# A change to a kernel

A Trainium2 kernel in raw Bass. Each change is traced through the code before it is run; then its result is given, and at the end why.

## The inputs

From the reference program:

~~~python
kernel_name = 'mk_adaln_d1_jaxref_r8_5b7c06'
~~~

The reference program's inputs, by name, type and shape:

~~~text
L0_attn_u: float32 [32, 256, 128]
L0_attn_pre_norm_w: float32 [128]
L0_attn_in_proj_w: float32 [384, 128]
L0_attn_short_w: float32 [384, 1, 3]
L0_attn_short_b: float32 [384]
L0_attn_log_poles: float32 [128, 16, 1]
L0_attn_residues: float32 [128, 16]
L0_attn_D_skip: float32 [128]
L0_attn_out_proj_w: float32 [128, 128]
L0_attn_post_norm_w: float32 [128]
L0_attn_l1_w: float32 [336, 128]
L0_attn_l2_w: float32 [336, 128]
L0_attn_l3_w: float32 [128, 336]
L0_ffn_gate_w: float32 [2, 128]
L0_ffn_w1: float32 [2, 128, 512]
L0_ffn_b1: float32 [2, 512]
L0_ffn_w2: float32 [2, 512, 128]
L0_ffn_b2: float32 [2, 128]
L0_ffn_sw1: float32 [128, 512]
L0_ffn_sb1: float32 [512]
L0_ffn_sw2: float32 [512, 128]
L0_ffn_sb2: float32 [128]
L0_c: float32 [32, 128]
L0_wmod: float32 [128, 768]
~~~

## The kernel

This version passes the check below. Parts that the changes do not touch are left out, as marked.

~~~python
from contextlib import ExitStack
import concourse.bass as bass
from concourse import mybir
F32 = mybir.dt.float32
F32R = mybir.dt.float32r
BF16 = mybir.dt.bfloat16
ALU = mybir.AluOpType
ACT = mybir.ActivationFunctionType
ds = bass.ds
P = 128
LN_EPS = 1e-5
RMS_EPS = 1e-6
TILES = 4
GT = TILES * P
def pack_columns(widths):
    at, out = 0, {}
    for name, w in widths:
        out[name] = (at, at + w)
        at += w
    return out, at
def setup_columns(batch, poles, length):
    return pack_columns([("cT", batch), ("residues", poles), ("log_poles", poles), ("d_skip", 1),
                         ("short_w", 9), ("short_b", 3), ("pre_w", 1), ("post_w", 1), ("gate", 2),
                         ("ident", P), ("time", length)])
def weight_columns(hidden):
    return pack_columns([("out", P), ("up_b", 3 * hidden // P)])
def split_columns(ff, hidden):
    return pack_columns([("l1", ff), ("l2", ff), ("up", 3 * hidden), ("gate", P)])
def adaln_block(nc, x, setup, wmod, win, weights, downs, raw, l3w, rows, out, batch, length, poles, ff, hidden):
    TOK = batch * length
    NG = TOK // GT
    NT = TOK // P
    SEQ = GT // length
    FFC = 3
    FW = ff // FFC
    HC = hidden // P
    UP = 3 * hidden // P
    CG = 8
    NCG = P // CG
    PARTS = 3
    REG = PARTS * CG * NT
    HW = 3 * P
    SLOTS = 5
    EARLY = SLOTS - 1
    HALF = CG // 2
    LAST = NCG - 1
    assert length == 2 * P and SEQ == 2 and ff % FFC == 0 and FW <= P and NCG % SLOTS == 1
    sc, setup_w = setup_columns(batch, poles, length)
    wc, weights_w = weight_columns(hidden)
    fc, split_w = split_columns(ff, hidden)
    raw_w = split_w - P
    MOD = 7
    RING = 4
    with ExitStack() as ctx:
        def sb(name, shape, dt=F32):
            return ctx.enter_context(nc.sbuf_tensor(name, shape, dt))
        def sem(name):
            return ctx.enter_context(nc.semaphore(name))
        bank = [ctx.enter_context(nc.psum_tensor(f"bank{i}", [P, 512], F32)) for i in range(8)]
        filt_dram = nc.dram_tensor("filter_parts", [P, PARTS * HW], BF16)
        mod_dram = nc.dram_tensor("modulation", [batch, 5 * P], F32)
# ... lines 62 to 67 left out
        x2T = sb("x2T", [P, TOK])
        xv = sb("xv", [P, NCG * REG], BF16)
        y_all = xv[:, :].bitcast(F32)
        half_w = HALF * PARTS * 2 * P
        stats = sb("stats", [P, TILES * 6])
        mv = sb("mv", [P, TILES * 2])
# ... lines 74 to 80 left out
        with ExitStack() as early:
            def sb1(name, width, dt=F32):
                return early.enter_context(nc.sbuf_tensor(name, [P, width], dt))
            toep_early = sb1("toep_early", EARLY * 2 * half_w, BF16)
            with ExitStack() as phase1_only:
                def sb0(name, width, dt=F32):
                    return phase1_only.enter_context(nc.sbuf_tensor(name, [P, width], dt))
# ... lines 88 to 105 left out
        def C(name):
            return cst[:, sc[name][0]:sc[name][1]]
        def W(name):
            return w_sb[:, wc[name][0]:wc[name][1]]
# ... lines 110 to 128 left out
        xvT_s trx xv1_s rest_s xv2_s rest_free
        conv_mm y_act y_dve
        yc_s trY yx_s up_mm up_act up_dve outp y2_s sumsq2 meps2 rms2 znorm_s trZ zT_hi zT_lo l3_mm xu_g xu_s ag_s xn_s
        gT_mm gT_s wd_hi wd_lo lo_dve lo_pool down_s ffoT_s trO g_now_s
        bn2 mvar2 veps2 rstd2_s cent2_s h2_s trH h2T_hi h2T_lo router x1_s x0_s fin
        xin_in mod3_in stored""".split()
        S = {n: sem(n) for n in names}
        toep_in = [sem(f"toep_in{i}") for i in range(2 * SLOTS)]
        passed = {str(e.engine): sem(f"passed{i}") for i, e in enumerate((nc.scalar, nc.vector, nc.gpsimd))}
        def toeplitz_half(i):
            t, at = (toep_early, i) if i < 2 * EARLY else (toep_late, i - 2 * EARLY)
            return t[:, at * half_w:(at + 1) * half_w]
        block = ctx.enter_context(nc.Block())
        x_tok = x.rearrange("(t p) c -> p t c", p=P)
        xin3 = xin[:, :].rearrange("p (t c) -> p t c", c=P)
        out_tok = out.rearrange("(t p) c -> p t c", p=P)
        res3 = res[:, :].rearrange("p (t c) -> p t c", c=P)
        def hold(engine, name, value):
            engine.wait_ge(S[name], value)
            engine.sem_inc(passed[str(engine.engine)], 1)
        def tok(s, j):
            return res[:, ds(s * GT + j * P, P)]
        def group(s):
            return res[:, ds(s * GT, GT)]
        def by_channel(ap):
            return ap.rearrange("p (j g c) -> p g c j", j=TILES, c=CG)
        def packed(ap):
            return ap.rearrange("p (g c j) -> p g c j", j=TILES, c=CG)
        def xv_part(n, s):
            v = xv[:, :].rearrange("p (g q) -> p g q", q=REG)[:, :, n * CG * NT:(n + 1) * CG * NT]
            return v.rearrange("p g (c t) -> p g c t", t=NT)[:, :, :, ds(s * TILES, TILES)]
        def y_group(s):
            v = y_all.rearrange("p (g q) -> p g q", q=REG // 2)[:, :, 0:CG * NT]
            return v.rearrange("p g (c t) -> p g c t", t=NT)[:, :, :, ds(s * TILES, TILES)]
        def mod_rows(first, count, s):
            v = mod_dram.ap()[ds(s * SEQ, SEQ), first * P:(first + count) * P]
            return bass.AP(tensor=v.tensor, offset=v.offset, ap=[[0, P]] + [list(d) for d in v.ap])
        def mod_tile(t, row, rows, b):
            at = (b * rows + row) * P
            return t[:, at:at + P]
        def per_sequence(t, row, rows):
            v = t[:, :].rearrange("p (b r c) -> p b r c", b=SEQ, r=rows)[:, :, row:row + 1, :]
            return v.to_broadcast([P, SEQ, TILES // SEQ, P])
        def tiles(ap):
            return ap.rearrange("p (b q c) -> p b q c", b=SEQ, c=P)
        def phase1(engine, step, setup_part=None):
            for s in range(P1_LAG):
                step(s, s % 2)
                if setup_part:
                    setup_part(s)
            with engine.Fori(P1_LAG // 2, NG // 2) as h:
                step(h * 2, 0, True)
                step(h * 2 + 1, 1, True)
            for s in range(NG, NG + P1_LAG):
                step(s, s % 2)
        def split_by_dve(g):
            return isinstance(g, int) and g >= NG - 2
        def split_rest(engine, g):
            engine.wait_ge(S["rest_s"], g + 2)
            engine.tensor_copy(xv_part(1, g), packed(rest[:, :])).then_inc(S["xv2_s"], 1)
            engine.wait_ge(S["xv2_s"], g + 1)
            engine.tensor_tensor(xv_part(2, g), packed(rest[:, :]), xv_part(1, g), ALU.subtract).then_inc(S["rest_free"], 1)
        def z_bank(n, odd_step, lag):
            return bank[(1, 5)[(odd_step + lag) % 2] + n]
        def has(s, g_lag, loop):
            return loop or 0 <= s - g_lag < NG
        def phase3(engine, step):
            step(0, True, False)
            step(1, True, True)
            with engine.Fori(2, NG) as s:
                step(s, True, True, done=True)
            step(NG, False, True, done=True)
        CB = bank[3:8]
        Y_ACT, Y_DVE = (SLOTS + 1) // 2, SLOTS // 2
        def all_y(engine):
            engine.wait_ge(S["y_act"], NCG // SLOTS * Y_ACT + 2)
            engine.wait_ge(S["y_dve"], NCG // SLOTS * Y_DVE + 1)
        def copy_y(engine, s):
            engine.tensor_copy(by_channel(yc[:, :]), y_group(s)).then_inc(S["yc_s"], 1)
        BEFORE = 7
        MLP = 2 * FFC
        KS = UP + MLP
        UB = bank[4:8]
        L3B = (bank[0], bank[2])
        SQT = TILES // SEQ
        DVE_FULL = (1, 2, 3, 4, 5)
        LO_POOL = (9,)
        def ffn_place(k):
            return k if k < BEFORE else k + MLP
        FFN_PLACES = [ffn_place(k) for k in range(UP)]
        MLP_PLACES = [BEFORE + j for j in range(MLP)]
        ALL = sorted(FFN_PLACES + MLP_PLACES)
        BY_ACT = set(FFN_PLACES + MLP_PLACES[0::2])
        BY_DVE = set([ffn_place(k) for k in DVE_FULL] + MLP_PLACES[1::2])
        def places(s):
            if isinstance(s, int) and s == 0:
                return MLP_PLACES
            return FFN_PLACES if isinstance(s, int) and s == NG else ALL
        def count(kind, s, q):
            here = sum(1 for i in places(s) if i in kind and i <= q)
            if isinstance(s, int) and s == 0:
                return here
            return sum(1 for i in MLP_PLACES if i in kind) + (s - 1) * len(kind) + here
        def filled(s, q):
            return count(set(ALL), s, q)
        def same_bank_before(s, q):
            here = [i for i in places(s) if i < q and i % 4 == q % 4]
            if here:
                return s, here[-1]
            if isinstance(s, int) and s == 0:
                return None
            return s - 1, [i for i in places(s - 1) if i % 4 == q % 4][-1]
        def slot_used(s, k):
            return (s - 1) * UP + k - RING + 1
        LO_DVE = [k for k in range(UP) if k not in LO_POOL]
        def ring(t, k):
            return t[:, (k % RING) * GT:(k % RING + 1) * GT]
        def low_of_hidden(engine, s, k):
            engine.wait_ge(S["up_act"], count(BY_ACT, s, ffn_place(k)))
            engine.tensor_tensor(ring(hid_lo, k), ring(hid, k), ring(hid_hi, k).bitcast(F32),
                                 ALU.subtract).then_inc(S["lo_pool" if k in LO_POOL else "lo_dve"], 1)
        @block.sync
        def _(sp):
            def row_copies(dst, first, count, partitions):
                src = bass.AP(tensor=rows.tensor, offset=first * P, ap=[[0, partitions], [1, count * P]])
                sp.dma_start(dst, src).then_inc(S["rows_in"], 16)
            sp.dma_start(cst[:, :], setup[:, 0:setup_w - length]).then_inc(S["setup_in"], 16)
            sp.dma_start(wmod_sb, wmod).then_inc(S["wmod_in"], 16)
            sp.dma_start(time, setup[:, setup_w - length:]).then_inc(S["time_in"], 16)
            row_copies(bias2, 0, 3, batch)
            row_copies(taps_row, 3, 6, P)
            sp.dma_start(win_sb, win).then_inc(S["win_in"], 16)
            sp.dma_start(res3[:, 0:P1_LAG * TILES, :], x_tok[:, 0:P1_LAG * TILES, :]).then_inc(S["x_in0"], 16)
            sp.dma_start(raw_sb, raw).then_inc(S["raw_in"], 16)
            sp.wait_ge(S["mod01_ready"], 1)
            sp.dma_start(mod_dram.ap()[:, 0:2 * P], mod_sb[:, 0:2 * P]).then_inc(S["mod01_out"], 16)
            sp.wait_ge(S["mod01_out"], 16)
            sp.dma_start(mod1[:, :], mod_rows(0, 2, 0)).then_inc(S["mod1_in"], 16)
            sp.wait_ge(S["mod_ready"], 1)
            sp.dma_start(mod_dram.ap()[:, 2 * P:], mod_sb[:, 2 * P:5 * P]).then_inc(S["mod_out"], 16)
            def load_x(first, end, done):
                tiles_of = slice(first * TILES, end * TILES)
                sp.dma_start(res3[:, tiles_of, :], x_tok[:, tiles_of, :]).then_inc(S[done], 16)
            def load_mod1(s):
                sp.wait_ge(S["h_s"], s)
                sp.dma_start(mod1[:, :], mod_rows(0, 2, s)).then_inc(S["mod1_in"], 16)
# ... lines 275 to 283 left out
            sp.wait_ge(S["filt_out"], 16)
            def load_toeplitz(cg, slot, half):
                src = filt_dram.ap()[ds(cg * CG + half * HALF, HALF), 0:1]
                rows = bass.AP(tensor=src.tensor, offset=src.offset, ap=[[1, P], [HW, HALF * PARTS], [1, 2 * P]])
                dst = toeplitz_half(2 * slot + half).rearrange("p (r k) -> p r k", k=2 * P)
                sp.dma_start(dst, rows).then_inc(toep_in[2 * slot + half], 16)
            for slot in range(EARLY):
                load_mod1(P1_LAG + slot)
                for h in range(2):
                    load_toeplitz(slot, slot, h)
            with sp.Fori(P1_LAG + EARLY, NG) as s:
                load_mod1(s)
            sp.wait_ge(S["zx2_s"], NG)
            sp.wait_ge(S["xvT_s"], NG)
            for h in range(2):
                load_toeplitz(EARLY, EARLY, h)
            def refill(r, slot):
                for h in range(2):
                    sp.wait_ge(S["conv_mm"], ((r - 1) * SLOTS + slot) * 2 + h + 1)
                    load_toeplitz(r * SLOTS + slot, slot, h)
            with sp.Fori(1, NCG // SLOTS) as r:
                for slot in range(SLOTS):
                    refill(r, slot)
            refill(NCG // SLOTS, 0)
            sp.wait_ge(S["conv_mm"], 2 * LAST)
            sp.dma_start(down_raw, downs).then_inc(S["down_in"], 16)
            sp.dma_start(xin3, x_tok[:, 0:TILES, :]).then_inc(S["xin_in"], 16)
            sp.dma_start(mod3[:, :], mod_rows(2, 3, 0)).then_inc(S["mod3_in"], 16)
            def load(s):
                sp.wait_ge(S["xn_s"], SEQ * (s + 1))
                sp.dma_start(xin3, x_tok[:, ds((s + 1) * TILES, TILES), :]).then_inc(S["xin_in"], 16)
                sp.wait_ge(S["h2_s"], s + 1)
                sp.dma_start(mod3[:, :], mod_rows(2, 3, s + 1)).then_inc(S["mod3_in"], 16)
            def store(g):
                sp.wait_ge(S["fin"], g + 1)
                sp.dma_start(out_tok[:, ds(g * TILES, TILES), :], res3[:, ds(g * TILES, TILES), :]).then_inc(S["stored"], 16)
            load(0)
            load(1)
            with sp.Fori(2, NG - 1) as s:
                store(s - 2)
                load(s)
            for g in range(NG - 3, NG):
                store(g)
            sp.wait_ge(S["stored"], 16 * NG)
        @block.scalar
        def _(act):
            act.wait_ge(S["setup_in"], 16)
            act.activation(silu_c[:, :], C("cT"), ACT.Silu).then_inc(S["silu"], 1)
            act.wait_ge(S["time_in"], 16)
            for n in range(poles):
                lp = C("log_poles")[:, n:n + 1]
                act.activation(decay[n], time, ACT.Exp, scale=lp).then_inc(S["decay_done"], 1)
            act.wait_ge(S["raw_in"], 16)
            l12, ups = slice(0, 2 * ff), slice(2 * ff, raw_w)
            act.activation(w_hi[:, l12], raw_sb[:, l12], ACT.Copy, scale=C("post_w"))
            act.activation(w_hi[:, ups], raw_sb[:, ups], ACT.Copy)
            act.wait_ge(S["gate_set"], 1)
            act.activation(w_hi[:, raw_w:], ident, ACT.Identity, scale=0.0, bias=gate_diff[:, :]).then_inc(S["w_hi_s"], 1)
            def step(s, odd, loop=False):
                if has(s, 2, loop):
                    hold(act, "rms1_s", s - 1)
                    if has(s, 3, loop):
                        hold(act, "trh", s - 2)
                    for j in range(TILES):
                        i = act.activation(hnorm[:, j * P:(j + 1) * P], tok(s - 2, j), ACT.Copy, scale=rms[:, j:j + 1])
                    i.then_inc(S["hnorm_s"], 1)
                if has(s, 2, loop):
                    act.wait_ge(S["trh"], s - 1)
                    act.activation(hT[odd][:, :], bank[0][:, :], ACT.Copy).then_inc(S["hT_s"], 1)
                if has(s, 1, loop):
                    hold(act, "h_s", s)
                    for j in range(TILES):
                        i = act.activation(bank[7][:, j * P:(j + 1) * P], tok(s - 1, j), ACT.Square, accum_out=sumsq[:, j:j + 1])
                    i.then_inc(S["sumsq1_s"], 1)
                if has(s, 3, loop):
                    for n, (k, dst, scale) in enumerate(((1, acc1, C("short_w")[:, 5:6]), (2, accv, 1.0))):
                        hold(act, "z_s", (s - 3) * 2 + n + 1)
                        if has(s, 4, loop):
                            hold(act, "xvT_s", s - 3)
                        act.activation(dst[:, :], z_bank(n, odd, 3)[:, :], ACT.Identity, scale=scale,
                                       bias=C("short_b")[:, k:k + 1]).then_inc(S["acc_s"], 1)
                if has(s, 3, loop):
                    if loop:
                        act.wait_ge(S["filt_out"], 16)
                        act.wait_ge(S["w_lo_s"], 1)
                    hold(act, "zx2_s", s - 2)
                    act.activation(x2T[:, ds((s - 3) * GT, GT)], bank[3][:, :], ACT.Identity,
                                   bias=C("short_b")[:, 0:1]).then_inc(S["x2_s"], 1)
                if has(s, 4, loop):
                    hold(act, "trx", s - 3)
                    act.activation(xv_part(0, s - 4), by_channel(bank[4][:, :]), ACT.Copy).then_inc(S["xv1_s"], 1)
            def setup_part(s):
                if s == P1_LAG - 1:
                    act.wait_ge(S["mod01_out"], 16)
                    act.wait_ge(S["mod_out"], 16)
                    act.wait_ge(S["filt_d"], 1)
                    act.wait_ge(S["win_scaled"], 2)
                    act.wait_ge(S["w_lo_pool"], 1)
            phase1(act, step, setup_part)
            def put(cg, b):
                hold(act, "conv_mm", 2 * (cg + 1))
                act.activation(y_all[:, ds(cg * (REG // 2), CG * NT)], CB[b][:, :], ACT.Copy).then_inc(S["y_act"], 1)
            act.activation(gelu_warm[:, :], gate_diff[:, :], ACT.Gelu_apprx_tanh)
            act.sem_inc(S["y_act"], 1)
            with act.Fori(0, NCG // SLOTS) as r:
                for b in range(0, SLOTS, 2):
                    put(r * SLOTS + b, b)
            put(LAST, 0)
            act.wait_ge(S["w_in"], 32)
            act.wait_ge(S["down_in"], 16)
            act.activation(w_down[0][:, :], down_raw, ACT.Copy).then_inc(S["wd_hi"], 1)
            def relu(s, k):
                q = ffn_place(k)
                bias = W("up_b")[:, k:k + 1]
                if k in DVE_FULL:
                    act.wait_ge(S["up_dve"], count(BY_DVE, s, q))
                    act.activation(ring(hid_hi, k), ring(hid, k), ACT.Copy).then_inc(S["up_act"], 1)
                    return
                act.wait_ge(S["up_mm"], filled(s, q))
                if not (isinstance(s, int) and slot_used(s, k) <= 0):
                    act.wait_ge(S["down_s"], slot_used(s, k))
                act.activation(ring(hid, k), UB[q % 4][:, :], ACT.Relu, bias=bias)
                act.activation(ring(hid_hi, k), UB[q % 4][:, :], ACT.Relu, bias=bias).then_inc(S["up_act"], 1)
            def step3(s, mixer, ffn, done=False):
                if ffn:
                    relu(s, 0)
                if mixer:
                    act.wait_ge(S["y2_s"], s + 1)
                    for j in range(TILES):
                        i = act.activation(junk2[:, j * P:(j + 1) * P], y2[:, j * P:(j + 1) * P], ACT.Square, accum_out=sumsq[:, j:j + 1])
                    i.then_inc(S["sumsq2"], 1)
                if ffn:
                    relu(s, 1)
                    relu(s, 2)
                if mixer:
                    act.wait_ge(S["rms2"], s + 1)
                    for j in range(TILES):
                        i = act.activation(znorm[:, j * P:(j + 1) * P], y2[:, j * P:(j + 1) * P], ACT.Copy, scale=rms[:, j:j + 1])
                    i.then_inc(S["znorm_s"], 1)
                if ffn:
                    relu(s, 3)
                    relu(s, 4)
                if mixer:
                    act.wait_ge(S["trZ"], s + 1)
                    act.activation(zT[0][:, :], bank[1][:, :], ACT.Copy).then_inc(S["zT_hi"], 1)
                if ffn:
                    for k in range(5, BEFORE):
                        relu(s, k)
                if mixer:
                    for n in range(FFC):
                        q = MLP_PLACES[2 * n]
                        act.wait_ge(S["up_mm"], filled(s, q))
                        act.activation(mlp[:, n * GT:(n + 1) * GT], UB[q % 4][0:FW, :], ACT.Gelu_apprx_tanh).then_inc(S["up_act"], 1)
                if ffn:
                    for k in range(BEFORE, UP):
                        relu(s, k)
                if mixer:
                    act.wait_ge(S["trH"], s + 1)
                    act.activation(h2T[0][:, :], bank[1][:, :], ACT.Copy).then_inc(S["h2T_hi"], 1)
                if ffn:
                    act.wait_ge(S["down_s"], s * UP)
                    act.wait_ge(S["g_now_s"], s)
                    for b in range(SEQ):
                        of_b = slice(b * length, (b + 1) * length)
                        i = act.activation(ffoT[:, of_b], bank[3][:, of_b], ACT.Identity, scale=g_now[:, 2 * b + 1:2 * b + 2],
                                           bias=g_now[:, 2 * b:2 * b + 1])
                    i.then_inc(S["ffoT_s"], 1)
            phase3(act, step3)
        @block.vector
        def _(dve):
# ... lines 454 to 458 left out
            def row(n, count=1):
                return mod_sb[:, n * P:(n + count) * P]
# ... lines 461 to 483 left out
            def sum_poles(first, end):
                for n in range(first, end):
                    dve.wait_ge(S["decay_done"], n + 1)
                    r = C("residues")[:, n:n + 1]
                    if n < 2:
                        dve.tensor_scalar(acc[n], decay[n], r, None, ALU.mult).then_inc(S["filt_acc"], 1)
                    else:
                        dve.wait_ge(S["filt_acc"], n - 1)
                        dve.scalar_tensor_tensor(acc[n % 2], decay[n], r, acc[n % 2], ALU.mult, ALU.add).then_inc(S["filt_acc"], 1)
# ... lines 493 to 511 left out
            def split_filter():
                taps = [filt_p[:, n * HW + P - 1:n * HW + P - 1 + length] for n in range(PARTS)]
                dve.wait_ge(S["filt_zero"], 1)
                dve.wait_ge(S["filt_d"], 1)
                dve.tensor_copy(taps[0], filt).then_inc(S["filt_1"], 1)
                dve.wait_ge(S["filt_1"], 1)
                dve.tensor_tensor(filt_r, filt, taps[0], ALU.subtract).then_inc(S["filt_2"], 1)
                dve.wait_ge(S["filt_2"], 1)
                dve.tensor_copy(taps[1], filt_r).then_inc(S["filt_3"], 1)
                dve.wait_ge(S["filt_3"], 1)
                dve.tensor_tensor(taps[2], filt_r, taps[1], ALU.subtract).then_inc(S["filt_ready"], 1)
            high = w_hi[:, :].bitcast(F32)
            def split_weights():
                dve.wait_ge(S["w_hi_s"], 1)
                dve.scalar_tensor_tensor(w_lo[:, 0:2 * ff], raw_sb[:, 0:2 * ff], C("post_w"), high[:, 0:2 * ff], ALU.mult, ALU.subtract)
                dve.scalar_tensor_tensor(w_lo[:, raw_w:], high[:, raw_w:], -1.0, gate_diff[:, :].to_broadcast([P, P]),
                                         ALU.mult, ALU.add).then_inc(S["w_lo_s"], 1)
# ... lines 529 to 532 left out
                                                 ALU.subtract, ALU.mult)
                i.then_inc(S[tag], 1)
                if meanwhile:
                    meanwhile()
                dve.wait_ge(S[tag], s + 1)
                dve.wait_ge(S[rstd_tag], s + 1)
                for j in range(TILES):
                    i = dve.scalar_tensor_tensor(dst(j), cent(j), rstd[:, j:j + 1],
                                                 mod_tile(rows, shift_row[0], shift_row[1], j * P // length),
                                                 ALU.mult, ALU.add)
                return i
            def statistics(s, bn, mvar):
                for j in range(TILES):
                    i = dve.bn_stats(stats[:, 6 * j:6 * j + 6], tok(s, j))
                i.then_inc(S[bn], 1)
                aggregate(s, bn, mvar)
            def aggregate(s, bn, mvar):
                hold(dve, bn, s + 1)
                for j in range(TILES):
                    i = dve.bn_aggr(mv[:, 2 * j:2 * j + 2], stats[:, 6 * j:6 * j + 6])
                i.then_inc(S[mvar], 1)
                dve.wait_ge(S[mvar], s + 1)
            def step(s, odd, loop=False):
                if has(s, 0, loop) and not (isinstance(s, int) and s == 0):
                    dve.wait_ge(S["x_in0"], 16)
                    if loop:
                        dve.wait_ge(S["x_in1"], 16)
                        dve.wait_ge(S["x_in2"], 16)
                    statistics(s, "bn1", "mvar1")
                if has(s, 3, loop):
                    def tap(lag):
                        v = acc1[:, :].rearrange("p (b t) -> p b t", t=length)[:, :, lag:length]
                        z = z_bank(0, odd, 3)[:, :].rearrange("p (b t) -> p b t", t=length)[:, :, 0:length - lag]
                        return dve.scalar_tensor_tensor(v, z, C("short_w")[:, 5 - lag:6 - lag], v, ALU.mult, ALU.add)
                    dve.wait_ge(S["acc_s"], (s - 3) * 2 + 1)
                    tap(1).then_inc(S["tap1"], 1)
                    dve.wait_ge(S["tap1"], s - 2)
                    tap(2).then_inc(S["conv_s"], 1)
                if has(s, 4, loop):
                    dve.wait_ge(S["xv1_s"], s - 3)
                    dve.wait_ge(S["rest_free"], s - 3)
                    dve.tensor_tensor(packed(rest[:, :]), by_channel(bank[4][:, :]), xv_part(0, s - 4),
                                      ALU.subtract).then_inc(S["rest_s"], 1)
                    if split_by_dve(s - 4):
                        split_rest(dve, s - 4)
                if has(s, 0, loop):
                    dve.wait_ge(S["mod1_in"], (s + 1) * 16)
                    normalise(s, lambda j: tok(s, j), lambda j: tok(s, j), mod1, (0, 2), (1, 2), "cent_s", "rstd1_s").then_inc(S["h_s"], 1)
            EARLY_POLES = 6
            def setup_part(s):
                if s == 0:
                    sum_poles(0, EARLY_POLES)
                elif s == 1:
                    sum_poles(EARLY_POLES, poles)
                elif s == 2:
                    split_filter()
                else:
                    split_weights()
            dve.wait_ge(S["x_in0"], 16)
            statistics(0, "bn1", "mvar1")
            scale_win()
            dve.sem_inc(S["rest_s"], 1)
            phase1(dve, step, setup_part)
            def put(cg, b):
                dve.wait_ge(S["conv_mm"], 2 * (cg + 1))
                dve.tensor_copy(y_all[:, ds(cg * (REG // 2), CG * NT)], CB[b][:, :]).then_inc(S["y_dve"], 1)
            dve.sem_inc(S["y_dve"], 1)
            with dve.Fori(0, NCG // SLOTS) as r:
                for b in range(1, SLOTS, 2):
                    put(r * SLOTS + b, b)
            all_y(dve)
            copy_y(dve, 0)
            def relu(s, k):
                q = ffn_place(k)
                dve.wait_ge(S["up_mm"], filled(s, q))
                if not (isinstance(s, int) and slot_used(s, k) <= 0):
                    dve.wait_ge(S["down_s"], slot_used(s, k))
                dve.tensor_scalar(ring(hid, k), UB[q % 4][:, :], W("up_b")[:, k:k + 1], 0.0, ALU.add, ALU.max).then_inc(S["up_dve"], 1)
            def low_part(parts, src, done):
                dve.tensor_tensor(parts[1][:, :], src, parts[0][:, :].bitcast(F32), ALU.subtract).then_inc(S[done], 1)
            def finish(g):
                dve.wait_ge(S["trO"], g + 1)
                dve.tensor_tensor(group(g), group(g), bank[0][:, :], ALU.add).then_inc(S["fin"], 1)
            def step3(s, mixer, ffn, done=False):
                if mixer:
                    dve.wait_ge(S["trY"], s + 1)
                    dve.tensor_tensor(yx[:, :], bank[0][:, :], x2T[:, ds(s * GT, GT)], ALU.mult).then_inc(S["yx_s"], 1)
                if ffn:
                    dve.wait_ge(S["router"], s)
                    for h in range(2):
                        i = dve.scalar_tensor_tensor(h2T1[h][:, :], bank[1][:, :], 0.0, h2T[h][:, :].bitcast(F32), ALU.is_gt, ALU.mult)
                    i.then_inc(S["x1_s"], 1)
                if mixer:
                    dve.wait_ge(S["outp"], s + 1)
                    dve.tensor_tensor(y2[:, :], bank[2][:, :], group(s), ALU.add).then_inc(S["y2_s"], 1)
                if isinstance(s, int) and s == 0:
                    dve.wait_ge(S["wd_hi"], 1)
                    dve.tensor_tensor(w_down[1][:, :], down_raw, w_down[0][:, :].bitcast(F32), ALU.subtract).then_inc(S["wd_lo"], 1)
                if ffn:
                    low_of_hidden(dve, s, 0)
                    relu(s, 1)
                    for k in range(1, 4):
                        relu(s, k + 1)
                        low_of_hidden(dve, s, k)
                    relu(s, 5)
                if mixer:
                    dve.wait_ge(S["zT_hi"], s + 1)
                    low_part(zT, bank[1][:, :], "zT_lo")
                if ffn:
                    for k in range(4, BEFORE):
                        low_of_hidden(dve, s, k)
                if done:
                    finish(s - 2)
                if mixer:
                    for n in range(FFC):
                        q = MLP_PLACES[2 * n + 1]
                        dve.wait_ge(S["up_mm"], filled(s, q))
                        dve.wait_ge(S["up_act"], count(BY_ACT, s, q))
                        m = mlp[:, n * GT:(n + 1) * GT]
                        dve.tensor_tensor(m, UB[q % 4][0:FW, :], m, ALU.mult).then_inc(S["up_dve"], 1)
                if ffn:
                    low_of_hidden(dve, s, 7)
                if mixer:
                    dve.wait_ge(S["xu_s"], s + 1)
                    def add_mlp(b):
                        dve.wait_ge(S["ag_s"], SEQ * s + b + 1)
                        dve.tensor_tensor(res[:, ds(s * GT + b * length, length)], y2[:, b * length:(b + 1) * length],
                                          xin[:, b * length:(b + 1) * length], ALU.add).then_inc(S["xn_s"], 1)
                    for b in range(SEQ):
                        dve.wait_ge(S["l3_mm"], SEQ * s + b + 1)
                        dve.tensor_tensor(tiles(y2[:, :])[:, b], tiles(L3B[b][:, :])[:, b], per_sequence(mod3, 0, 3)[:, b],
                                          ALU.mult).then_inc(S["ag_s"], 1)
                        add_mlp(b)
# ... lines 666 to 670 left out
                    normalise(s, lambda j: hn2[:, j * P:(j + 1) * P], lambda j: cent2[:, j * P:(j + 1) * P], mod3, (1, 3), (2, 3),
                              "cent2_s", "rstd2_s", (lambda: low_of_hidden(dve, s, 8)) if ffn else None).then_inc(S["h2_s"], 1)
                elif ffn:
                    low_of_hidden(dve, s, 8)
# ... lines 675 to 683 left out
        def _(pool):
            pool.sem_inc(S["rest_free"], 1)
            pool.memset(filt_p, 0.0).then_inc(S["filt_zero"], 1)
            pool.memset(half[:, :], -0.5).then_inc(S["half_set"], 1)
            pool.wait_ge(S["half_set"], 1)
            def inverse_root(dst, src, mul, eps, mid, done, n):
                pool.tensor_scalar(dst, src, mul, eps, ALU.mult, ALU.add).then_inc(S[mid], 1)
                pool.wait_ge(S[mid], n)
                pool.tensor_tensor(dst, dst, half[:, :], ALU.pow).then_inc(S[done], 1)
            var = mv[:, :].rearrange("p (j k) -> p j k", k=2)[:, :, 1]
            def rms_scale(s, loop):
                hold(pool, "sumsq1_s", s)
                if has(s, 2, loop):
                    hold(pool, "hnorm_s", s - 1)
                inverse_root(rms[:, :], sumsq[:, :], 1.0 / P, RMS_EPS, "meps1", "rms1_s", s)
            def step(s, odd, loop=False):
                if isinstance(s, int) and 0 < s < P1_LAG:
                    rms_scale(s, loop)
                if has(s, 0, loop):
# ... lines 703 to 705 left out
                    inverse_root(rstd[:, :], var, 1.0, LN_EPS, "veps1", "rstd1_s", s + 1)
                if has(s, 1, loop) and not (isinstance(s, int) and s < P1_LAG):
                    rms_scale(s, loop)
                if has(s, 3, loop):
# ... lines 710 to 714 left out
                    pool.tensor_tensor(dst[:, :, ::-1], a, v, ALU.mult).then_inc(S["xvT_s"], 1)
                if has(s, 4, loop) and not split_by_dve(s - 4):
                    split_rest(pool, s - 4)
            def setup_part(s):
                if s == 0:
                    pool.wait_ge(S["w_hi_s"], 1)
                    for at in range(2 * ff, raw_w, hidden):
                        i = pool.tensor_tensor(w_lo[:, at:at + hidden], raw_sb[:, at:at + hidden],
                                               w_hi[:, at:at + hidden].bitcast(F32), ALU.subtract)
                    i.then_inc(S["w_lo_pool"], 1)
            phase1(pool, step, setup_part)
            def step3(s, mixer, ffn, done=False, last=False):
                if mixer:
                    hold(pool, "sumsq2", s + 1)
# ... lines 729 to 737 left out
                if mixer:
# ... lines 739 to 742 left out
                    pool.tensor_tensor(xin[:, :], xin[:, :], cent2[:, :], ALU.add).then_inc(S["xu_s"], 1)
                    if not last:
                        if isinstance(s, int) and s == 0:
                            all_y(pool)
                        pool.wait_ge(S["trY"], s + 1)
                        copy_y(pool, s + 1)
                    hold(pool, "mvar2", s + 1)
                    inverse_root(rstd[:, :], var, 1.0, LN_EPS, "veps2", "rstd2_s", s + 1)
                if ffn:
                    for k in LO_POOL:
                        low_of_hidden(pool, s, k)
            step3(0, True, False)
            step3(1, True, True)
            with pool.Fori(2, NG - 1) as s:
                step3(s, True, True, done=True)
            step3(NG - 1, True, True, done=True, last=True)
            step3(NG, False, True, done=True)
        @block.tensor
        def _(pe):
            pe.wait_ge(S["silu"], 1)
            pe.wait_ge(S["wmod_in"], 16)
            pe.matmul(bank[5][0:batch, :], silu_c[:, :], wmod_sb[:, 0:512], start=True, stop=True)
            pe.matmul(bank[6][0:batch, 0:256], silu_c[:, :], wmod_sb[:, 512:768], start=True, stop=True).then_inc(S["mod_mm"], 1)
            pe.wait_ge(S["mod_ready"], 1)
            for k, row in enumerate((5, 6)):
                i = pe.transpose(bank[4][:, k * batch:(k + 1) * batch], mod_sb[:, row * P:(row + 1) * P], ident[0:batch, 0:batch])
            i.then_inc(S["gT_mm"], 1)
            pe.wait_ge(S["win_scaled"], 2)
            pe.wait_ge(S["gT_s"], 1)
            def transposes(dst, src):
                for j in range(TILES):
                    i = pe.transpose(dst[:, j * P:(j + 1) * P], src[:, j * P:(j + 1) * P], ident)
                return i
            def by_sequence(ap):
                return ap.rearrange("p (b t) -> p b t", t=length)
            def with_taps(dst, h, first):
                for lag in range(3):
                    at = (first + 2 - lag) * P
                    i = pe.matmul(by_sequence(dst[:, :])[:, :, lag:], win_taps[:, at:at + P],
                                  by_sequence(h[:, :])[:, :, 0:length - lag], start=lag == 0, stop=lag == 2,
                                  skip_group_check=True)
                return i
            def step(s, odd, loop=False):
                if has(s, 2, loop):
                    pe.wait_ge(S["hnorm_s"], s - 1)
                    if has(s, 3, loop):
                        pe.wait_ge(S["hT_s"], s - 2)
                    transposes(bank[0], hnorm).then_inc(S["trh"], 1)
                if has(s, 4, loop):
                    pe.wait_ge(S["xvT_s"], s - 3)
                    pe.wait_ge(S["rest_s"], s - 3)
                    transposes(bank[4], xvT).then_inc(S["trx"], 1)
                if has(s, 3, loop):
                    if has(s, 4, loop):
                        pe.wait_ge(S["x2_s"], s - 3)
                    with_taps(bank[3], hT[1 - odd], 0).then_inc(S["zx2_s"], 1)
                if has(s, 2, loop):
                    pe.wait_ge(S["hT_s"], s - 1)
                    if has(s, 4, loop):
                        pe.wait_ge(S["conv_s"], s - 3)
                    pe.matmul(z_bank(0, odd, 2)[:, :], win_x1[:, :], hT[odd][:, :], start=True, stop=True).then_inc(S["z_s"], 1)
                    if has(s, 4, loop):
                        pe.wait_ge(S["acc_s"], (s - 3) * 2)
                    with_taps(z_bank(1, odd, 2), hT[odd], 3).then_inc(S["z_s"], 1)
            phase1(pe, step)
            pe.wait_ge(S["rest_free"], NG + 1)
            pe.wait_ge(S["x2_s"], NG)
            def convolve(r, slot):
                if slot % 2 == 0:
                    pe.wait_ge(S["y_act"], r * Y_ACT + slot // 2 + 1)
                else:
                    pe.wait_ge(S["y_dve"], r * Y_DVE + slot // 2 + 1)
                dst = CB[slot][:, :].rearrange("p (c b h) -> p c b h", c=CG, h=2)
                for c in range(CG):
                    if c % HALF == 0:
                        pe.wait_ge(toep_in[2 * slot + c // HALF], (r + 1) * 16)
                    T = toeplitz_half(2 * slot + c // HALF)
                    first = True
                    for part_t in range(PARTS):
                        for part_x in range(PARTS - part_t):
                            at_x = (r * SLOTS + slot) * REG + part_x * CG * NT + c * NT
                            last = part_t == PARTS - 1
                            rows = xv[:, ds(at_x, NT)].rearrange("p (b h) -> p b h", h=2)
                            t0 = ((c % HALF) * PARTS + part_t) * 2 * P
                            pe.matmul(dst[:, c, :, :], T[:, t0:t0 + P], rows, start=first, stop=False,
                                      skip_group_check=True)
                            i = pe.matmul(dst[:, c, :, 1], T[:, t0 + P:t0 + 2 * P], rows[:, :, 0], start=False,
                                          stop=last, skip_group_check=True)
                            first = False
                    if c % HALF == HALF - 1:
                        i.then_inc(S["conv_mm"], 1)
            with pe.Fori(0, NCG // SLOTS) as r:
                for slot in range(SLOTS):
                    convolve(r, slot)
            convolve(NCG // SLOTS, 0)
            pe.wait_ge(S["w_lo_s"], 1)
            pe.wait_ge(S["w_lo_pool"], 1)
            pe.wait_ge(S["w_in"], 32)
            def bank_free(s, q):
                before = same_bank_before(s, q)
                if before is None:
                    return
                if before[1] in BY_DVE:
                    pe.wait_ge(S["up_dve"], count(BY_DVE, *before))
                else:
                    pe.wait_ge(S["up_act"], count(BY_ACT, *before))
            def split_matmul(dst, column, width, src):
                for w, x, first, last in ((w_hi, src[0], True, False), (w_hi, src[1], False, False), (w_lo, src[0], False, True)):
                    i = pe.matmul(dst, w[:, column:column + width], x[:, :], start=first, stop=last)
                return i
            def up(s, first, end=None):
                for k in range(first, end or first + 1):
                    q = ffn_place(k)
                    bank_free(s, q)
                    split_matmul(UB[q % 4][:, :], fc["up"][0] + k * P, P, (h2T, h2T1, h2T0)[k // HC]).then_inc(S["up_mm"], 1)
            def down(s, k):
                if k in LO_POOL:
                    pe.wait_ge(S["lo_pool"], (s - 1) * len(LO_POOL) + LO_POOL.index(k) + 1)
                else:
                    pe.wait_ge(S["lo_dve"], (s - 1) * len(LO_DVE) + LO_DVE.index(k) + 1)
                hi, lo = (w[:, k * P:(k + 1) * P] for w in w_down)
                for w, x, n in ((hi, hid_hi, 0), (hi, hid_lo, 1), (lo, hid_hi, 2)):
                    i = pe.matmul(bank[3][:, :], w, ring(x, k), start=k == 0 and n == 0, stop=k == UP - 1 and n == 2)
                i.then_inc(S["down_s"], 1)
            def transpose_output(g):
                pe.wait_ge(S["ffoT_s"], g + 1)
                transposes(bank[0], ffoT).then_inc(S["trO"], 1)
            def step3(s, mixer, ffn, done=False):
                if mixer:
                    pe.wait_ge(S["yc_s"], s + 1)
                    transposes(bank[0], yc).then_inc(S["trY"], 1)
                if ffn:
                    pe.wait_ge(S["h2T_hi"], s)
                    pe.wait_ge(S["h2T_lo"], s)
                    split_matmul(bank[1][:, :], fc["gate"][0], P, h2T).then_inc(S["router"], 1)
                    up(s, 0)
                if mixer:
                    pe.wait_ge(S["yx_s"], s + 1)
                    for j in range(TILES):
                        i = pe.matmul(bank[2][:, j * P:(j + 1) * P], yx[:, j * P:(j + 1) * P], W("out"), start=True, stop=True)
                    i.then_inc(S["outp"], 1)
                if done:
                    transpose_output(s - 2)
                if ffn:
                    up(s, 1, 4)
                    if isinstance(s, int) and s == 1:
                        pe.wait_ge(S["wd_lo"], 1)
                    down(s, 0)
                    pe.wait_ge(S["x1_s"], s)
                    up(s, 4, 6)
                    down(s, 1)
                if mixer:
                    pe.wait_ge(S["znorm_s"], s + 1)
                    transposes(bank[1], znorm).then_inc(S["trZ"], 1)
                if ffn:
                    down(s, 2)
                    down(s, 3)
                    up(s, 6)
                if mixer:
                    pe.wait_ge(S["zT_hi"], s + 1)
                    pe.wait_ge(S["zT_lo"], s + 1)
# ... lines 904 to 936 left out
def kernel(**inputs):
# ... lines 938 to 945 left out
    def chunks(w, rows):
        return w.reshape(-1, rows, w.shape[-1]).transpose(1, 0, 2).reshape(rows, -1)
# ... lines 948 to 964 left out
    arrays = {k: np.ascontiguousarray(v) for k, v in arrays.items()}
    nc = bacc.Bacc("TRN2", target_bir_lowering=False, num_devices=1)
    aps = {k: nc.dram_tensor(k, v.shape, mybir.dt.from_np(v.dtype), kind="ExternalInput").ap() for k, v in arrays.items()}
    out = nc.dram_tensor("out", (batch * length, d), F32, kind="ExternalOutput").ap()
# ... lines 969 to 973 left out
~~~

## The check

Each version is built for the chip and then run in the instruction-level simulator with its race detector on. The run must end, and the outputs must be finite and agree with the reference within bounds. A version can fail by a data race, a semaphore race, a deadlock, NaN or inf, wrong values, a read of memory that it has not written, or a refusal by the build. The simulator fills memory that was never written with NaN and refuses most reads of bytes that still belong to an earlier tile.

## Change 1, to the kernel above

~~~diff
--- before.py
+++ after.py
@@ -201,8 +201,8 @@
         CB = bank[3:8]
         Y_ACT, Y_DVE = (SLOTS + 1) // 2, SLOTS // 2
         def all_y(engine):
-            engine.wait_ge(S["y_act"], NCG // SLOTS * Y_ACT + 2)
-            engine.wait_ge(S["y_dve"], NCG // SLOTS * Y_DVE + 1)
+            engine.wait_ge(S["y_act"], (NCG // SLOTS + 1) * Y_ACT + 1)
+            engine.wait_ge(S["y_dve"], (NCG // SLOTS + 1) * Y_DVE)
         def copy_y(engine, s):
             engine.tensor_copy(by_channel(yc[:, :]), y_group(s)).then_inc(S["yc_s"], 1)
         BEFORE = 7
@@ -384,7 +384,7 @@
                 hold(act, "conv_mm", 2 * (cg + 1))
                 act.activation(y_all[:, ds(cg * (REG // 2), CG * NT)], CB[b][:, :], ACT.Copy).then_inc(S["y_act"], 1)
             act.activation(gelu_warm[:, :], gate_diff[:, :], ACT.Gelu_apprx_tanh)
-            act.sem_inc(S["y_act"], 1)
+            act.sem_inc(S["y_act"], Y_ACT)
             with act.Fori(0, NCG // SLOTS) as r:
                 for b in range(0, SLOTS, 2):
                     put(r * SLOTS + b, b)
@@ -596,7 +596,7 @@
             def put(cg, b):
                 dve.wait_ge(S["conv_mm"], 2 * (cg + 1))
                 dve.tensor_copy(y_all[:, ds(cg * (REG // 2), CG * NT)], CB[b][:, :]).then_inc(S["y_dve"], 1)
-            dve.sem_inc(S["y_dve"], 1)
+            dve.sem_inc(S["y_dve"], Y_DVE)
             with dve.Fori(0, NCG // SLOTS) as r:
                 for b in range(1, SLOTS, 2):
                     put(r * SLOTS + b, b)
@@ -807,15 +807,18 @@
             phase1(pe, step)
             pe.wait_ge(S["rest_free"], NG + 1)
             pe.wait_ge(S["x2_s"], NG)
-            def convolve(r, slot):
+            def bank_emptied(r, slot):
                 if slot % 2 == 0:
                     pe.wait_ge(S["y_act"], r * Y_ACT + slot // 2 + 1)
                 else:
                     pe.wait_ge(S["y_dve"], r * Y_DVE + slot // 2 + 1)
+            def convolve(r, slot, last_one=False):
                 dst = CB[slot][:, :].rearrange("p (c b h) -> p c b h", c=CG, h=2)
                 for c in range(CG):
                     if c % HALF == 0:
                         pe.wait_ge(toep_in[2 * slot + c // HALF], (r + 1) * 16)
+                    if c == HALF + 1 and not last_one:
+                        bank_emptied(*((r, slot + 1) if slot + 1 < SLOTS else (r + 1, 0)))
                     T = toeplitz_half(2 * slot + c // HALF)
                     first = True
                     for part_t in range(PARTS):
@@ -831,10 +834,11 @@
                             first = False
                     if c % HALF == HALF - 1:
                         i.then_inc(S["conv_mm"], 1)
+            bank_emptied(0, 0)
             with pe.Fori(0, NCG // SLOTS) as r:
                 for slot in range(SLOTS):
                     convolve(r, slot)
-            convolve(NCG // SLOTS, 0)
+            convolve(NCG // SLOTS, 0, last_one=True)
             pe.wait_ge(S["w_lo_s"], 1)
             pe.wait_ge(S["w_lo_pool"], 1)
             pe.wait_ge(S["w_in"], 32)
~~~

### Trace

1. The hunks, in order.
 - `all_y`: the final thresholds on `y_act` and `y_dve`, read by `dve` and `pool` before phase 3.
 - Scalar: the opening `act.sem_inc(S["y_act"], ...)` goes from 1 to `Y_ACT`.
 - Vector: the opening `dve.sem_inc(S["y_dve"], ...)` goes from 1 to `Y_DVE`.
 - Tensor: the bank wait leaves the head of `convolve`, becomes `bank_emptied(r, slot)`, and is issued at `c == HALF + 1` of the previous convolution. It touches `CB = bank[3:8]`.
 - Tensor: `bank_emptied(0, 0)` comes before the loop, and the tail call gets `last_one=True`.

2. Constants. `NCG = 128 // 8 = 16`, `SLOTS = 5`, `NCG // SLOTS = 3`, `Y_ACT = 3` (slots 0, 2, 4), `Y_DVE = 2` (slots 1, 3), `HALF = 4`, `LAST = 15`. Slots 0 to 4 are banks 3 to 7.

3. Totals in `all_y`. Scalar performs 3 × 3 puts plus `put(LAST, 0)`, ten increments; with the opening 3 that is 13. The new wait is (3 + 1) × 3 + 1 = 13. Vector performs 3 × 2 = 6 puts; with 2 that is 8, and the wait is 4 × 2 = 8. The old totals were 11 against 11 and 7 against 7. Both new waits need every put and can be met.

4. What one bank wait now means on the scalar side: `y_act >= r*3 + slot//2 + 1` with 3 given at the start, so the puts needed are (r−1)·3 + slot//2 + 1.
 - r = 0: slots 0, 2, 4 need 0 puts (values 1, 2, 3 against the opening 3).
 - r = 1, slot 0: value 4, one put, which is `put(0, 0)`, the last reader of bank 3.
 - r = 1, slot 2: value 5, two puts, the second being `put(2, 2)` on bank 5.
 - r = 2, slot 4: value 9, six puts, the sixth being cg 9 on bank 7.
 - r = 3, slot 0: value 10, seven puts, the seventh being cg 10 on bank 3.
 Each threshold names exactly the previous read of the same bank.

5. The vector side: `y_dve >= r*2 + slot//2 + 1` with 2 given. r = 1, slot 1: value 3, one put, cg 1 on bank 4. r = 1, slot 3: value 4, two puts, cg 3 on bank 6. r = 2, slot 3: value 6, four puts, cg 8 on bank 6. These are exact too.

6. Is every `convolve` preceded by its wait? `convolve(0, 0)` has the explicit call. Within a trip, slot s waits for slot s + 1 at c = 5. Slot 4 waits for `(r + 1, 0)`, which on trips r = 0, 1, 2 serves (1,0), (2,0) and (3,0). The last of these is the tail call, and it waits for nothing further. No start is left out and none is waited under the wrong r.

7. Can the earlier wait lock? At (0, 4), c = 5, PE waits for `put(0, 0)`, which holds on `conv_mm >= 2`, reached at the end of (0, 0). At (2, 4), c = 5, PE waits for cg 10, which needs `conv_mm >= 22`; PE has finished 14 convolutions, so it is at least 28. At (1, 0), c = 5, PE waits for cg 1 on the vector side, needing 4 with at least 10 reached. Earlier puts on each queue need less still. The Toeplitz refills wait only on `conv_mm`, whose half increment at c = 3 precedes the moved wait and whose second half follows a satisfiable wait. No cycle forms.

8. The old thresholds did more: at r = 0, slot 2 needed `put(0, 0)`, slot 3 needed one vector put, and slot 4 needed two scalar puts. Those ordered phase 1 accesses of banks 5, 6 and 7 before PE's writes. Is that order now lost? The remaining waits are `pe.wait_ge(S["rest_free"], NG + 1)` and `pe.wait_ge(S["x2_s"], NG)`.
 - Bank 7: the writes are the scalar `ACT.Square` ones, the last at s = NG. The last `x2_s` increment is on the scalar activation at s = NG + 2, later on the same queue. The PSUM page of the Trainium skill states that the scalar queue is strict FIFO. There is also an explicit chain: `sumsq1_s`, then pool's `rms1_s`, then `hnorm_s`, on which PE waits. Ordered.
 - Bank 6: scalar reads it as `z_bank(1, odd, 3)`, last at s = NG + 2, before the `x2T` activation of the same step. Covered by `x2_s`.
 - Bank 5: scalar reads are covered in the same way. The vector taps read it, last at s = NG + 2. The increments of `rest_free` number 1 from pool's start plus NG, and the final one is `split_rest(dve, NG - 1)` at s = NG + 3, since `split_by_dve` takes the last two groups. That follows the taps on the same queue, with further waits between. Covered by the full count NG + 1.

9. Banks 3 and 4. Bank 3's last reader is the `x2_s` activation itself. Bank 4 is read by the scalar `xv1_s` copy, on which vector waits, and then by the vector subtraction giving `rest_s`, before the last `rest_free`. Both are closed without `y_act` or `y_dve`. So the opening credits carry no ordering duty, even though `sem_inc` is not a completion signal for `gelu_warm`.

10. Can different increments meet a wait? `y_act` is raised only by scalar: the opening increment in program order, then puts in FIFO order. A put cannot fire before PE has passed `bank_emptied(0, 0)`, which needs the opening increment. `y_dve`: the vector puts wait `conv_mm >= 4`, and the opening increment sits ahead of them on the same queue. Every threshold therefore has one meeting increment.

11. Is an increment by 3 or 2 legal? The Trainium skill gives compute semaphores a step of 1. That describes increments on engine instructions; whether the explicit `sem_inc` takes a larger value the Trainium skill does not say. The argument is an ordinary count passed to the same call. This remains a small risk at the build.

12. SBUF overlap. `y_all` is a view of `xv`. Group cg's put writes inside group cg's REG region, and still waits `conv_mm` of 2(cg+1), after all reads of that region. PE running further ahead reads other groups only. `dst` and the `start` flags are untouched: each c finishes its sums before the next c's `start`.

13. Later users. The loads into `down_raw`, `xin` and `mod3` wait `conv_mm >= 30`. Their placement is left out; by that count PE has passed `y_act` values above 4, so `gelu_warm` and all phase 1 work are done. The phase 3 writes of banks 4 to 7 sit behind `yc_s`, which follows `all_y`, and so behind every put. Lines 729 to 742 and 904 to 936 are left out and not guessed at.

14. Weighing. No bank is written before its previous reader, no count is unreachable, and the totals agree. The riskiest new access is the first write of bank 7 at r = 0, slot 4, which no longer waits for a put; `pe.wait_ge(S["x2_s"], NG)` closes it. The remaining doubt is the larger `sem_inc` value. The forecast is a pass.

Verdict before the run: it passes the check (chance of passing: 91 in 100).

### Result

The version passed the check.

## Why change 1 passed

A near version deadlocked:

~~~text
DeadlockException: Deadlock detected!
simulate(): machine quiescent with 5 timeline(s) still parked — deadlock:
  Core 0: PE waits for ACT, ACT waits for PE.
  The program has branches, so an instruction said to be still to come may never run.
  Core 0: PE is stuck at I-4405 (FusedRegOps, just before kernel.py:830): y_act (Sem162) is 3 and must be >= 4. ACT I-686 (Activation, kernel.py:385) adds 1 on each pass of its loop, and ACT is stuck in that loop at I-707; 3 more instructions would add to it.
[cut]
~~~

From that version to this one:

~~~diff
--- before.py
+++ after.py
@@ -202,6 +202,6 @@
         Y_ACT, Y_DVE = (SLOTS + 1) // 2, SLOTS // 2
         def all_y(engine):
-            engine.wait_ge(S["y_act"], NCG // SLOTS * Y_ACT + 2)
-            engine.wait_ge(S["y_dve"], NCG // SLOTS * Y_DVE + 1)
+            engine.wait_ge(S["y_act"], (NCG // SLOTS + 1) * Y_ACT + 1)
+            engine.wait_ge(S["y_dve"], (NCG // SLOTS + 1) * Y_DVE)
         def copy_y(engine, s):
             engine.tensor_copy(by_channel(yc[:, :]), y_group(s)).then_inc(S["yc_s"], 1)
@@ -385,5 +385,5 @@
                 act.activation(y_all[:, ds(cg * (REG // 2), CG * NT)], CB[b][:, :], ACT.Copy).then_inc(S["y_act"], 1)
             act.activation(gelu_warm[:, :], gate_diff[:, :], ACT.Gelu_apprx_tanh)
-            act.sem_inc(S["y_act"], 1)
+            act.sem_inc(S["y_act"], Y_ACT)
             with act.Fori(0, NCG // SLOTS) as r:
                 for b in range(0, SLOTS, 2):
@@ -597,5 +597,5 @@
                 dve.wait_ge(S["conv_mm"], 2 * (cg + 1))
                 dve.tensor_copy(y_all[:, ds(cg * (REG // 2), CG * NT)], CB[b][:, :]).then_inc(S["y_dve"], 1)
-            dve.sem_inc(S["y_dve"], 1)
+            dve.sem_inc(S["y_dve"], Y_DVE)
             with dve.Fori(0, NCG // SLOTS) as r:
                 for b in range(1, SLOTS, 2):
~~~

The moved wait now runs inside a convolution, at `c == HALF + 1`, so it may only ask for copies of convolutions that are already finished. The tightest place is slot 4, which waits for slot 0 of the next trip: `r * Y_ACT + slot // 2 + 1` with r = 1 gives 4.

With the near version's opening credit of 1, value 4 takes three scalar puts, of cg 0, 2 and 4. `put` for cg 4 holds on `conv_mm` >= 10, but PE has only reached 9: four convolutions and the first half of the fifth. `y_act` stops at 1 + 2 = 3, exactly the message's "is 3 and must be >= 4", with PE and ACT waiting for each other.

`act.sem_inc(S["y_act"], Y_ACT)` prevents this. With credit 3, value 4 takes only cg 0's put, the previous reader of bank 3, needing `conv_mm` >= 2. The same holds each trip.

`all_y` rises with the credits to 13 and 8, the full totals, so it still waits for every put. The vector credit of 1 would not have locked by count (not run): r = 1, slot 3 would need cg 6's put at 14, with 15 reached. The deciding rule, that a wait must not need an increment that follows it, comes from code and message.

On a chip. No chip run of this version is shown, and a pass in the simulator leaves that open.

The trace in hindsight. The forecast was right. Steps 4 and 7 decided it: each threshold names the previous reader of its bank, and that reader's `conv_mm` need has already been met. Their numbers recount correctly. Step 8 rightly checked the phase 1 ordering that the old, stricter thresholds also gave.

Step 1 is slightly false: "read by `dve` and `pool` before phase 3". Pool calls `all_y(pool)` inside `step3` at s = 0, after earlier work of that step; nothing rests on this.

The result settles step 11's doubt for the build and simulator: `sem_inc` by 3 and 2 is accepted. Step 13 named left-out lines without resting the verdict on them.

To carry over. When a wait for a freed bank is moved ahead into the preceding unit of work, recount the opening credit so that each threshold needs only copies of units already finished, and raise every later total by the same amount.
